# A change to a kernel

A Trainium2 kernel in raw Bass for eight cores. Each change is traced through the code before it is run; then its result is given, and at the end why.

## The kernel

This version passes the check below. Parts that the changes do not touch are left out, as marked.

~~~python
import numpy as np
import ml_dtypes
import concourse.bass as bass
import concourse.mybir as mybir
# ... lines 5 to 10 stand in the diff
AX = mybir.AxisListType
bfdt = ml_dtypes.bfloat16
D = 1024
H = 16
# ... lines 15 to 20 stand in the diff
    W_uk = np.asarray(inp["L0_attn_W_uk"], f32)
    b_uq = np.asarray(inp["L0_attn_b_uq"], f32)
    b_uk = np.asarray(inp["L0_attn_b_uk"], f32)
    W_qr = np.asarray(inp["L0_attn_W_qr"], f32)
    W_kr = np.asarray(inp["L0_attn_W_kr"], f32)
    b_qr = np.asarray(inp["L0_attn_b_qr"], f32)
    b_kr = np.asarray(inp["L0_attn_b_kr"], f32)
    def cat_nope(W, b):
        Wc = np.zeros((W.shape[0], 128 * NP), f32)
        bc = np.zeros((128, NP), f32)
        for p in range(NP):
# ... lines 32 to 49 left out
    inv_freq = (1.0 / (10000.0 ** (np.arange(0, 8, 2, dtype=f32) / np.float32(8.0)))).astype(f32)
    t = (np.arange(S, dtype=f32) / np.float32(40.0)).astype(f32)
# ... lines 52 to 54 left out
    cosT = np.zeros((128, S), f32)
    sinT = np.zeros((128, S), f32)
# ... lines 57 to 61 left out
    def rows(W):
# ... lines 63 to 69 left out
    return dict(
        Wq_cat=Wq_cat, Wk_cat=Wk_cat, Wqr_jm=Wqr_jm, Wkr_l=rows(Wkr_jm), small=small,
# ... lines 72 to 76 left out
        Wdkv_l=rows(np.asarray(inp["L0_attn_W_dkv"], f32)),
        Wdq_l=rows(np.asarray(inp["L0_attn_W_dq"], f32)),
# ... lines 79 to 81 left out
        a_l=rows(np.asarray(inp["L0_ffn_a"], f32)),
    )
SEMS = (
    "ld_small", "ld_buv", "ld_wdkv", "ld_wdq", "ld_wkr", "ld_wk", "ld_wuv", "ld_wq", "ld_tail",
    "ld_ht0", "ld_ht1", "ld_ht2", "ld_ht3", "ld_tabk0", "ld_tabk1", "ld_h0", "ld_tabq", "st_cq0", "st_cq1",
    "st_rk0", "st_rk1",
    "ld_krot0", "ld_krot1", "ld_cq", "st_rqa", "st_rqc",
    "ld_qr0", "ld_qr1", "ld_qr2", "ld_qr3", "ld_qr4", "ld_qr5", "ld_qr6", "ld_qr7",
    "ld_rec", "st_wo", "st_wf", "ld_wj0", "ld_wj1", "st_max", "ld_max",
# ... lines 91 to 101 stand in the diff
    NQT = S // 512
# ... lines 103 to 112 stand in the diff
    din("h", (S, D))
    din("hG", (NSP, 128, 4096))
    din("Wdkv_l", (128, 1024))
    din("Wdq_l", (128, 1024))
    din("Wq_cat", (128, 1024))
    din("Wk_cat", (128, 1024))
    din("Wqr_jm", (128, 256))
    din("Wkr_l", (128, 2048))
    din("W_uv", (128, 1024))
# ... lines 122 to 125 left out
    din("cosT", (128, S), BF16)
    din("sinT", (128, S), BF16)
    din("ident", (128, 128), BF16)
    din("small", (128, 6 + 2 * NP))
# ... lines 130 to 132 left out
    out_d = nc.dram_tensor("out", [S, D], F32, kind="ExternalOutput").ap()
    def scratch(name, shape, dt):
        return nc.dram_tensor(name, list(shape), dt, kind="Internal").ap()
    rotk_scr = scratch("rotk_scr", [256, S], BF16)
    rotq_scr = scratch("rotq_scr", [256, 1024], BF16)
    cq_scr = scratch("cq_scr", [128, S], BF16)
# ... lines 139 to 142 left out
    sbt = nc.alloc_sbuf_tensor
    Ksb = sbt("Ksb", [128, NP * S], BF16)
    Vsb = sbt("Vsb", [128, NKC * 1024], BF16)
    Qsb = sbt("Qsb", [128, NP * 512], BF16)
    Psb = sbt("Psb", [128, 4096], BF16)
    osb = sbt("osb", [128, 2 * NP * 512], BF16)
    wbuf = sbt("wbuf", [128, 8192], BF16)
    X = sbt("X", [128, 2048], F32)
    x1b = sbt("x1b", [128, 1024], BF16)
    wq_sb = sbt("wq_sb", [128, 1024], BF16)
    wqr_sb = sbt("wqr_sb", [128, 256], BF16)
    a_sb = sbt("a_sb", [128, 128], BF16)
    bpad_sb = sbt("bpad_sb", [128, 1024], BF16)
    bo_sb = sbt("bo_sb", [128, 1024], BF16)
    bf_sb = sbt("bf_sb", [128, 1024], BF16)
    ident_sb = sbt("ident_sb", [128, 128], BF16)
    ones_sb = sbt("ones_sb", [128, 32], BF16)
    cq_sb = sbt("cq_sb", [128, 512], BF16)
    cos_sb = sbt("cos_sb", [128, 512], BF16)
    sin_sb = sbt("sin_sb", [128, 512], BF16)
    qra = sbt("qra", [128, 512], BF16)
    qrs = sbt("qrs", [128, 512], BF16)
# ... lines 165 to 170 stand in the diff
    bqc_sb, bkc_sb = small_sb[:, 2:2 + NP], small_sb[:, 2 + NP:2 + 2 * NP]
    bqr_sb, bkr_sb = small_sb[:, 2 + 2 * NP:4 + 2 * NP], small_sb[:, 4 + 2 * NP:6 + 2 * NP]
    eps_sb = sbt("eps_sb", [128, 1], F32)
    bns = sbt("bns", [128, 12], F32)
    mv = sbt("mv", [128, 2], F32)
    vare = sbt("vare", [128, 1], F32)
    half_sb = sbt("half_sb", [128, 1], F32)
    rstd = sbt("rstd", [128, 1], F32)
    gmax = sbt("gmax", [128, 9], F32)
    scl = sbt("scl", [128, 3], F32)
    wjs = sbt("wjs", [128, 4 * 32], F32)
    assert nc.sbuf_bytes_remaining >= 0
    PS = nc.alloc_psum_tensor("PS", [128, 4096], F32)
    PSb = PS.ap().bitcast(BF16)
    def bank(b):
        return PS[:, 512 * b:512 * (b + 1)]
# ... lines 187 to 190 left out
    def osb_pair(qt, p):
        o = 4096 * (qt % 2) + 512 * p
        return osb[:, o:o + 512]
# ... lines 194 to 205 left out
    cqst = (x1b[:, 0:512], x1b[:, 512:1024])
    rbcb = rbc.ap().bitcast(BF16)
    krs = rbcb[:, 512:1024]
    v_last = 1024 * (NKC - 4)
    kra = (Vsb[:, v_last:v_last + 512], rbcb[:, 0:512])
    krc = (Vsb[:, v_last + 512:v_last + 1024], rec.ap().bitcast(BF16))
    kcos = (bo_sb[:, 0:512], bo_sb[:, 512:1024])
    ksin = (bf_sb[:, 0:512], bf_sb[:, 512:1024])
    def ht_total(s):
# ... lines 215 to 233 stand in the diff
        tail, more = T > 0, nx < NQT
        seq = []
        if tail:
            seq.append((when_q7, ("qp", T, 7)))
            for sub in range(4):
                for half in range(2):
                    for i in range(4):
                        seq.append((8, ("o", qt, sub, half, i)))
                    if sub and half == 0:
                        seq.append((0, ("tr", qt, sub - 1)))
        if more:
            for k in range(2):
                seq.append((106, ("qr", nx, k)))
            seq.append((112, ("qp", nx, 0)))
            seq.append((112, ("qp", nx, 1)))
        if tail:
            seq.append((114, ("tr", qt, 3)))
        if more:
            seq.append((112, ("qp", nx, 2)))
        if tail:
            for sub in range(4):
                seq.append((122, ("z", qt, sub)))
                for half in range(2):
                    for i in range(5):
                        seq.append((122, ("f", qt, sub, half, i)))
        if more:
            for p in range(3, 7):
                seq.append((32 * p + 34, ("qp", nx, p)))
        when = {}
# ... lines 263 to 270 stand in the diff
            e = when["qr", nx, 1]
            for k in range(5):
                at(T, e + 1 + 2 * k, ("rope", nx, k))
            at(T, e + 13, ("rs", nx))
            for p in range(7):
                at(T, max(when["qp", nx, p] + 1, e + 20), ("qs", nx, p))
            at(nx, when_q7 + 1, ("qs", nx, 7))
        if tail:
            ap_t = []
            for ph, kind, i in ((1, "o", 3), (2, "f", 4)):
                for sub in range(4):
                    e = when[kind, qt, sub, 1, i]
                    at(T, e + 2, ("la", qt, ph, sub))
                    at(T, e + 4, ("ap", qt, ph, sub))
                    ap_t.append(e + 4)
            for i in range(4):
                at(T, when["o", qt, 3, 1, i] + 0.1, ("wf", qt, i))
                at(T, when["f", qt, 3, 1, i] + 0.1, ("wo", qt, i))
            for n in range(8):
                at(T, ap_t[n - 2] + 4 if n >= 2 else 1.0 + n, ("xl", qt, 1 + n // 4, n % 4))
    for j in range(16):
        t = 16 + 7 * j if j < 8 else 96 + 10 * (j - 8)
        at(0, t, ("wj", j))
        at(0, (16 + 7 * (j - 2) if j < 10 else 96 + 10 * (j - 10)) + 2 if j >= 2 else 0.5, ("wl", j))
    at(0, 82, ("ws", 0))
    for c in range(4):
        at(0, 12 + 14 * c, ("wo", -1, c))
        at(0, 24 + 14 * c, ("wos", c))
    events.sort()
    bg_at = {}
    misc_no = {}
    n_misc = 0
    for k in range(2):
        misc_no["qr", 0, k] = n_misc
        n_misc += 1
    for p in range(NP):
# ... lines 307 to 314 stand in the diff
                misc_no[st] = n_misc
                n_misc += 1
    def misc_of(st):
        last = {"o": 3, "f": 4}
        return misc_no[st[:4] + (last[st[0]],)] if st[0] in last else misc_no[st]
    def ln_no(qt, ph, sub):
# ... lines 321 to 328 stand in the diff
        ld_ht = [sem["ld_ht%d" % b] for b in range(4)]
        st_rk = (sem["st_rk0"], sem["st_rk1"])
        ld_krot = (sem["ld_krot0"], sem["ld_krot1"])
        ld_tabk = (sem["ld_tabk0"], sem["ld_tabk1"])
        st_cq = (sem["st_cq0"], sem["st_cq1"])
        ld_qr = [sem["ld_qr%d" % p] for p in range(8)]
        ld_wj = (sem["ld_wj0"], sem["ld_wj1"])
        ld_wo = [sem["ld_wo%d" % c] for c in range(4)]
        ld_wf = [sem["ld_wf%d" % c] for c in range(4)]
# ... lines 338 to 342 left out
        def _(sp):
# ... lines 344 to 350 left out
            def q_step(st):
                qt, par = st[1], st[1] % 2
                tau = 512 * qt
                if st[0] == "ql":
                    if qt:
                        sp.wait_ge(st_cq[par], 16 * cq_stores(qt))
                        sp.wait_ge(sem["mm_misc"], misc_no["qp", qt - 1, 7] + 1)
                        sp.wait_ge(sem["rope_q"], 5 * qt)
# ... lines 359 to 364 left out
                if st[0] == "rs":
                    sp.wait_ge(sem["ev_misc"], misc_no["qr", qt, 1] + 1)
                    sp.dma_start(out=rotq_scr[128:256, 512 * par:512 * (par + 1)],
                                 in_=qrc[:, :]).then_inc(sem["st_rqc"], 16)
                    sp.wait_ge(sem["rope_q"], 5 * qt + 5)
                    sp.dma_start(out=rotq_scr[0:128, 512 * par:512 * (par + 1)],
                                 in_=qra[:, :]).then_inc(sem["st_rqa"], 16)
                if st[0] == "qs":
# ... lines 373 to 375 left out
                    sp.wait_ge(sem["ev_misc"], misc_no["qp", qt, p] + 1)
                    for r0, hh in ((48, 2 * p), (112, 2 * p + 1)):
                        src = rotq_scr[:, 512 * par:512 * (par + 1)].rearrange(
                            "(b j s) c -> b j s c", b=2, j=8)[:, :, hh:hh + 1, :].rearrange(
                            "b j s c -> (b j s) c")
                        sp.dma_start(out=Qsb[r0:r0 + 16, 512 * p:512 * (p + 1)], in_=src
                                     ).then_inc(ld_qr[p], 16)
            def rot_load(s):
# ... lines 384 to 388 left out
                for r0, odd in ((48, 0), (112, 1)):
                    src = rotk_scr[:, tau:tau + 512].rearrange(
                        "(bj p two) c -> bj p two c", p=NP, two=2)[:, :, odd, :]
                    dst = Ksb[r0:r0 + 16, 0:NP * S].rearrange("r (p c) -> r p c", c=S)[
# ... lines 393 to 396 left out
            for s in range(NSP):
# ... lines 398 to 401 left out
                sp.wait_ge(sem["rope_k"], 5 * s + 5)
# ... lines 403 to 412 left out
                    q_step(("ql", 0))
                if s == 3:
                    q_step(("rs", 0))
                if s >= 4:
                    for p in range(NP):
                        if q0_at[2 + p][0] == s - 1 or (s == 4 and q0_at[2 + p][0] < s - 1):
                            q_step(("qs", 0, p))
            rot_load(NSP - 1)
            for p in range(NP):
# ... lines 422 to 428 stand in the diff
                    for hh in range(2):
                        for q in range(2):
                            for r in range(2):
                                sp.dma_start(
                                    out=rbc[64 * hh + 32 * r:64 * hh + 32 * (r + 1),
                                            256 * q:256 * (q + 1)],
                                    in_=rec[64 * hh + 32 * q:64 * hh + 32 * (q + 1), :]
                                ).then_inc(sem["ld_rec"], 16)
            def tail_step(st):
# ... lines 438 to 453 left out
                if st[0] == "ap":
                    qt, ph, sub = st[1:]
                    n = ln_no(qt, ph, sub)
                    sp.wait_ge(sem["ln_dve"], 4 * n + 4)
# ... lines 458 to 488 left out
                    sp.dma_start(out=wf_p[:, 1024 * c:1024 * (c + 1)], in_=x1b[:, :]
                                 ).then_inc(sem["st_wf"], 16)
            for g in range(NG + 1):
                for P, k in ep_at.get(g, ()):
                    ep_step(P, k)
                for st in bg_at.get(g, ()):
                    if st[0] in ("ql", "qs", "rs"):
                        q_step(st)
                    else:
# ... lines 498 to 503 stand in the diff
                                     in_=wf_p[:, 2048 * c:2048 * (c + 1)]
# ... lines 505 to 510 stand in the diff
                                     ).then_inc(ld_xe[i], 16)
            for i in range(4):
                for hf in range(2):
                    sp.wait_ge(sem["fin_e"], 2 * i + hf + 1)
                    sp.dma_start(out=out_d[512 * LAST + 128 * i:512 * LAST + 128 * (i + 1),
                                           512 * hf:512 * (hf + 1)],
                                 in_=XE[i][:, 512 * hf:512 * (hf + 1)]).then_inc(sem["st_end"], 16)
            sp.wait_ge(st_out[0], 16 * 2 * LAST)
            sp.wait_ge(st_out[1], 16 * 2 * LAST)
            sp.wait_ge(sem["st_end"], 16 * 8)
        @block.gpsimd
        def _(gp):
# ... lines 523 to 547 left out
            gp.memset(ones_sb[:, :], 1.0).then_inc(sem["init"], 1)
# ... lines 549 to 554 left out
            gp.wait_ge(sem["rope_k"], 5 * NSP)
# ... lines 556 to 559 left out
            def tail_step(st):
                if st[0] == "xl":
# ... lines 562 to 566 left out
                    gp.tensor_tensor(Xt(n), Xt(n), (bo_sb if ph == 1 else bf_sb)[:, :], op=ALU.add
                                     ).then_inc(sem["bias_in"], 1)
                if st[0] == "la":
# ... lines 570 to 572 left out
                    gp.wait_ge(sem["ln_dve"], 4 * n + 3)
                    gp.tensor_tensor(vare[:, :], mv[:, 1:2], eps_sb[:, 0:1], op=ALU.add
# ... lines 575 to 578 left out
                if st[0] == "ap" and st[2] == 1:
                    qt, ph, sub = st[1:]
                    n = ln_no(qt, ph, sub)
                    gp.wait_ge(sem["ln_dve"], 4 * n + 4)
# ... lines 583 to 589 left out
                if st[0] == "wo":
# ... lines 591 to 596 left out
                        ).then_inc(ld_wo[c], 16)
                    else:
                        gp.wait_ge(sem["mm_misc"], misc_no["f", qt, 3, 1, 4] + 1)
                        gp.dma_start(out=wbuf[:, 2048 * c:2048 * (c + 1)],
                                     in_=wo_p[:, 2048 * c:2048 * (c + 1)]).then_inc(ld_wo[c], 16)
                if st[0] == "wf":
                    qt, c = st[1:]
                    gp.wait_ge(sem["st_wf"], 128)
                    gp.wait_ge(sem["st_wo"], 64)
# ... lines 606 to 615 stand in the diff
                gp.wait_ge(sem["ld_tail"], 64)
                gp.tensor_tensor(XE[i], XE[i], bo_sb[:, :], op=ALU.add).then_inc(sem["bias_e"], 1)
            for i in range(4):
                gp.wait_ge(sem["x1_e"], i + 1)
                gp.tensor_tensor(XE[i], XE[i], bf_sb[:, :], op=ALU.add).then_inc(sem["bias_e"], 1)
        @block.tensor
        def _(pe):
            def q_step(st):
                qt = st[1]
                n = misc_no[st]
                out = bank(7) if qt else bank(1)
                if st[0] == "qr":
# ... lines 628 to 633 left out
                    if n:
                        pe.wait_ge(sem["ev_misc"], n)
                    pe.matmul(out, wqr_sb[:, 128 * blk:128 * (blk + 1)], cq_sb[:, :]
                              ).then_inc(sem["mm_misc"], 1)
                if st[0] == "qp":
                    p = st[2]
                    pe.wait_ge(sem["ev_misc"], n)
                    pe.matmul(out, wq_sb[:, 128 * p:128 * (p + 1)], cq_sb[:, :]
                              ).then_inc(sem["mm_misc"], 1)
            def ckv_mm(s):
# ... lines 644 to 650 left out
                for c in range(8):
                    if s == 0 and c == 4:
                        pe.wait_ge(ld_ht[0], ht_total(0))
                    m = pe.matmul(bank(0), wdkv_sb[:, 128 * c:128 * (c + 1)],
                                  hT[:, 512 * c:512 * (c + 1)], start=(c == 0), stop=(c == 7))
                m.then_inc(sem["mm_ckv"], 1)
            def kr_cq_mm(s, n):
                hT, c = hTb[s % 4], n % 8
                if n < 16:
# ... lines 660 to 664 left out
                    m = pe.matmul(bank(2 + blk),
# ... lines 666 to 669 left out
                else:
                    if n == 16 and s == 0:
                        pe.wait_ge(sem["ld_wdq"], 16)
                    if n == 16 and s:
                        pe.wait_ge(sem["ev_cq"], s)
                        done = sum(1 for a, _ in q0_at if a <= s)
                        pe.wait_ge(sem["ev_misc"], done)
                    m = pe.matmul(bank(1), wdq_sb[:, 128 * c:128 * (c + 1)],
# ... lines 678 to 680 left out
            def kv_mm(s, k):
# ... lines 682 to 689 left out
                pe.matmul(bank(4 + k % 2), wk_sb[:, 128 * k:128 * (k + 1)], ckv
                          ).then_inc(sem["mm_kn"], 1)
                i, half = k // 2, k % 2
                if 8 * s + k >= 2:
                    pe.wait_ge(sem["ev_v"], 8 * s + k - 1)
                pe.matmul(bank(6 + half), ckv[:, 128 * i:128 * (i + 1)],
# ... lines 696 to 708 left out
            def tail_step(st):
                qt = st[1]
                if st[0] == "o":
                    sub, half, c2 = st[2:]
                    if c2 == 0:
                        pe.wait_ge(sem["ev_misc"], misc_of(st))
                    for c in (2 * c2, 2 * c2 + 1):
                        if sub == 0 and half == 0:
                            pe.wait_ge(sem["nrm_done"], NP * qt + c + 1)
                            if c % 2 == 0:
                                pe.wait_ge(ld_wo[c2], 16 * (qt + 1))
                        m = pe.matmul(bank(7), osb_tok(qt, sub, c),
# ... lines 721 to 724 left out
                if st[0] == "tr":
                    sub = st[2]
                    pe.wait_ge(sem["ev_misc"], misc_no[st])
# ... lines 728 to 732 left out
                if st[0] == "z":
                    sub = st[2]
                    pe.wait_ge(sem["ev_misc"], misc_no[st])
                    if qt == 0 and sub == 0:
                        pe.wait_ge(sem["ld_tail"], 64)
                    for c in range(8):
                        m = pe.matmul(PS[0:16, 3584:3712], a_sb[:, 16 * c:16 * (c + 1)],
                                      osb_tok(qt, sub, c), start=(c == 0), stop=(c == 7))
                    m.then_inc(sem["mm_misc"], 1)
                if st[0] == "f":
                    sub, half, c2 = st[2:]
                    if c2 == 0:
                        pe.wait_ge(sem["ev_misc"], misc_of(st))
                    if sub == 0 and half == 0 and c2 < 4:
                        pe.wait_ge(ld_wf[c2], 16 * (qt + 1))
                    for c in range(2 * c2, min(8, 2 * c2 + 2)):
                        pe.matmul(bank(7), osb_tok(qt, sub, c),
                                  wbuf[:, 1024 * c + 512 * half:1024 * c + 512 * (half + 1)],
                                  start=(c == 0), stop=False)
                    if c2 == 4:
# ... lines 753 to 771 stand in the diff
                    k0 = S * p + 128 * kc
                    m = pe.matmul(PS[:, b0 + 512 * hh:b0 + 512 * (hh + 1)],
# ... lines 774 to 793 stand in the diff
                if g == 0:
                    pe.wait_ge(sem["init"], 4)
                if first and P:
                    pe.wait_ge(sem["den_free"], P)
                for u in (g, g + 1):
                    for j in range(4):
                        p0 = 1024 * (u % 4) + 256 * j
                        m = pe.matmul(PS[32 * j:32 * (j + 1), 3072:3328], ones_sb[:, :],
                                      Psb[:, p0:p0 + 256], start=first and u == g,
                                      stop=last and u > g)
# ... lines 804 to 809 stand in the diff
                    if st[0] in ("qr", "qp"):
# ... lines 811 to 816 stand in the diff
            for i in range(4):
                for half in range(2):
                    for c in range(8):
                        if i == 0 and half == 0:
                            pe.wait_ge(sem["nrm_done"], NP * LAST + c + 1)
                            if c % 2 == 0:
                                pe.wait_ge(ld_wo[c // 2], 16 * (LAST + 1))
                        m = pe.matmul(bank(2 * i + half), osb_tok(LAST, i, c),
                                      wbuf[:, 1024 * c + 512 * half:1024 * c + 512 * (half + 1)],
# ... lines 826 to 834 left out
            def lora(i):
                b0 = 1024 * i + 512
                pe.wait_ge(sem["x1t_e"], i + 1)
                for c in range(8):
                    m = pe.matmul(PS[0:16, b0:b0 + 128], a_sb[:, 16 * c:16 * (c + 1)],
                                  osb_tok(LAST, i, c), start=(c == 0), stop=(c == 7))
                m.then_inc(sem["mm_ze"], 1)
            def ffn(i):
                if i == 0:
                    pe.wait_ge(sem["ld_wfk"], 64)
                for half in range(2):
                    if half:
                        pe.wait_ge(sem["z_e"], i + 1)
                    for c in range(8):
                        pe.matmul(bank(2 * i + half), osb_tok(LAST, i, c),
# ... lines 850 to 853 left out
                    pe.matmul(bank(2 * i + half), zbe[i], bpad_sb[:, 512 * half:512 * (half + 1)],
# ... lines 855 to 862 left out
        def _(act):
            def kr_evac(s, blk):
# ... lines 865 to 867 left out
                act.activation((krc if blk else kra)[s % 2], bank(2 + blk), AF.Identity,
                               bias=bkr_sb[:, blk:blk + 1]).then_inc(sem["ev_kr"], 1)
            for s in range(NSP + 1):
                if s == 0:
                    act.wait_ge(sem["ld_small"], 32)
                if s < NSP:
# ... lines 874 to 876 left out
                    act.activation(ckv_sb[s % 2], bank(0), AF.Identity, bias=bdkv_sb[:, 0:1]
                                   ).then_inc(sem["ev_ckv"], 1)
                for k in range(8):
                    if s:
                        t0 = S * k + 512 * (s - 1)
                        act.wait_ge(sem["mm_kn"], 8 * (s - 1) + k + 1)
                        act.activation(Ksb[:, t0:t0 + 512], bank(4 + k % 2), AF.Identity,
# ... lines 884 to 888 left out
                if s < NSP:
# ... lines 890 to 892 left out
                    act.activation(cqst[s % 2] if s else cq_sb[:, :], bank(1), AF.Identity,
                                   bias=bdq_sb[:, 0:1]).then_inc(sem["ev_cq"], 1)
            for g in range(NG):
                act.wait_ge(sem["s_done"], g + 1)
                if g >= 4:
                    act.wait_ge(sem["pv_done"], g - 3)
                if g == 0:
                    act.wait_ge(sem["init"], 4)
                if g == 2:
# ... lines 902 to 908 stand in the diff
                n = 4 * ph + i
                act.wait_ge(sem["mv_e"], n + 1)
                act.activation(cell[i][:, c0 + 14:c0 + 15], cell[i][:, c0 + 13:c0 + 14], AF.Ln,
                               bias=eps_sb[:, 0:1]).then_inc(sem["lnr_e"], 1)
                act.wait_ge(sem["lnr_e"], 2 * n + 1)
                act.activation(cell[i][:, c0 + 15:c0 + 16], cell[i][:, c0 + 14:c0 + 15], AF.Exp,
                               scale=-0.5).then_inc(sem["lnr_e"], 1)
            for i in range(5):
                if i < 4:
                    inv_std(i, 0)
                    act.wait_ge(sem["nb_e"], i + 1)
                    act.activation(x1be[i], XE[i], AF.Identity, bias=cell[i][:, 14:15],
                                   scale=cell[i][:, 15:16]).then_inc(sem["x1b_e"], 1)
                if i >= 1:
                    act.wait_ge(sem["tr_e"], i)
                    act.activation(osb_sub(LAST, i - 1),
# ... lines 925 to 927 left out
            for i in range(4):
                inv_std(i, 1)
                act.wait_ge(sem["nb_e"], 4 + i + 1)
                for hf in range(2):
                    act.activation(XE[i][:, 512 * hf:512 * (hf + 1)],
                                   XE[i][:, 512 * hf:512 * (hf + 1)], AF.Identity,
                                   bias=cell[i][:, 30:31], scale=cell[i][:, 31:32]
                                   ).then_inc(sem["fin_e"], 1)
        @block.vector
        def _(dve):
# ... lines 938 to 940 left out
            def rot_mult(a, sw, cos, sin, name, n0):
                dve.wait_ge(sem[name], n0 + 2)
                dve.tensor_tensor(a, a, cos, op=ALU.mult).then_inc(sem[name], 1)
                dve.tensor_tensor(sw, sw, sin, op=ALU.mult).then_inc(sem[name], 1)
            def rot_add(a, sw, name, n0):
                dve.wait_ge(sem[name], n0 + 4)
                dve.tensor_tensor(a, a, sw, op=ALU.add).then_inc(sem[name], 1)
            def q_step(st):
                qt = st[1]
                if st[0] == "qr":
                    blk = st[2]
                    dve.wait_ge(sem["mm_misc"], misc_no[st] + 1)
                    if qt:
                        dve.wait_ge(sem["st_rqc" if blk else "st_rqa"], 16 * qt)
# ... lines 955 to 961 stand in the diff
                        dve.wait_ge(sem["ld_tabq"], 32 * (qt + 1))
                        dve.wait_ge(sem["ev_misc"], misc_no["qr", qt, 0] + 1)
                        if qt:
                            dve.wait_ge(sem["rope_q"], 5 * qt)
                        dve.tensor_copy(qrs[0:64, :], qra[64:128, :]).then_inc(sem["rope_q"], 1)
                    if k == 1:
                        dve.tensor_copy(qrs[64:128, :], qra[0:64, :]).then_inc(sem["rope_q"], 1)
                    if k == 2:
                        dve.wait_ge(sem["rope_q"], 5 * qt + 2)
                        dve.tensor_tensor(qra[:, :], qra[:, :], cos_sb[:, :], op=ALU.mult
                                          ).then_inc(sem["rope_q"], 1)
                    if k == 3:
                        dve.tensor_tensor(qrs[:, :], qrs[:, :], sin_sb[:, :], op=ALU.mult
                                          ).then_inc(sem["rope_q"], 1)
                    if k == 4:
                        rot_add(qra[:, :], qrs[:, :], "rope_q", 5 * qt)
                if st[0] == "qp":
# ... lines 979 to 987 stand in the diff
                    dve.wait_ge(sem["ld_buv"], 16)
                if s == NSP - 1 and k == 0:
                    dve.wait_ge(st_rk[0], 32 * (NSP // 2))
                dve.wait_ge(sem["mm_v"], 8 * s + k + 1)
                v0 = 1024 * (4 * s + i) + 512 * half
                dve.tensor_tensor(Vsb[:, v0:v0 + 512], bank(6 + half),
                                  buv_sb[:, 512 * half:512 * (half + 1)], op=ALU.add
                                  ).then_inc(sem["ev_v"], 1)
            for s in range(NSP + 1):
                a, n0 = kra[s % 2], 5 * s
                for k in range(8):
# ... lines 999 to 1002 left out
                    if s < NSP and k == 3:
                        dve.wait_ge(sem["ev_kr"], 2 * s + 1)
                        if s:
                            dve.wait_ge(sem["rope_k"], n0)
                        rot_swap(a, krs, "rope_k")
                    if s < NSP and k == 4:
                        dve.wait_ge(ld_tabk[s % 2], 32 * (s // 2 + 1))
                        rot_mult(a, krs, kcos[s % 2], ksin[s % 2], "rope_k", n0)
                    if s < NSP and k == 5:
                        rot_add(a, krs, "rope_k", n0)
                    if s == q0_at[1][0] and k == 7:
                        for i in range(5):
                            q_step(("rope", 0, i))
# ... lines 1016 to 1036 stand in the diff
                if half:
                    dve.wait_ge(sem["ln_dve"], 4 * n + 2)
                    dve.bn_aggr(mv[:, :], bns[:, :]).then_inc(sem["ln_dve"], 1)
            def tail_step(st):
                if (st[0], st[-1]) in (("o", 3), ("f", 4)):
                    qt, sub, half = st[1:4]
                    n = ln_no(qt, 1 if st[0] == "o" else 2, sub)
                    m = misc_of(st)
                    dve.wait_ge(sem["mm_misc"], m + 1)
                    dve.wait_ge(sem["bias_in"], n + 1)
                    dve.tensor_tensor(Xh(n, half), bank(7), Xh(n, half), op=ALU.add
                                      ).then_inc(sem["ev_misc"], 1)
                    dve.wait_ge(sem["ev_misc"], m + 1)
                    stats(n, half)
                if st[0] == "ap":
                    n = ln_no(*st[1:])
                    dve.wait_ge(sem["ln_rstd"], 2 * n + 2)
                    dve.tensor_scalar(Xt(n), Xt(n), mv[:, 0:1], rstd[:, 0:1], op0=ALU.subtract,
                                      op1=ALU.mult).then_inc(sem["ln_dve"], 1)
                if st[0] == "tr":
                    qt, sub = st[1:]
                    dve.wait_ge(sem["mm_misc"], misc_no[st] + 1)
                    dve.tensor_copy(osb_sub(qt, sub),
                                    PSb[:, 7168:8192].rearrange("p (c t) -> p c t", t=128)
                                    ).then_inc(sem["ev_misc"], 1)
                if st[0] == "z":
# ... lines 1063 to 1066 left out
                    dve.tensor_copy(zb_sb[0:16, :], PS[0:16, 3584:3712]).then_inc(sem["ev_misc"], 1)
                if st[0] == "wj":
# ... lines 1069 to 1077 left out
                    if j >= 8:
                        dve.wait_ge(sem["wscl"], 4)
                        dve.tensor_scalar(Xt(j), Xt(j), scl[:, 2:3], MAGIC, op0=ALU.mult,
                                          op1=ALU.add).then_inc(sem["wq1"], 1)
# ... lines 1082 to 1087 left out
                        dve.tensor_scalar(x1b[:, :], Xt(j), MAGIC, scl[:, 1:2], op0=ALU.subtract,
                                          op1=ALU.mult).then_inc(sem["wqz"], 1)
                if st[0] == "ws":
                    dve.wait_ge(sem["ld_max"], 16)
                    dve.tensor_reduce(scl[:, 0:1], wjs[:, :], axis=AX.X, op=ALU.max
                                      ).then_inc(sem["wscl"], 1)
                    dve.wait_ge(sem["wscl"], 2)
                    dve.tensor_scalar(scl[:, 1:2], scl[:, 0:1], float(np.float32(1.0 / 7.0)), None,
                                      op0=ALU.mult).then_inc(sem["wscl"], 1)
                    dve.wait_ge(sem["wscl"], 3)
                    dve.reciprocal(scl[:, 2:3], scl[:, 1:2]).then_inc(sem["wscl"], 1)
# ... lines 1099 to 1104 stand in the diff
                    else:
                        tail_step(st)
            cell = [wjs[:, 32 * i:32 * (i + 1)] for i in range(4)]
            def add_stats(i, ph):
                c0 = 16 * ph
                for half in range(2):
                    n = 8 * ph + 2 * i + half
                    hs = slice(512 * half, 512 * (half + 1))
                    dve.wait_ge(sem["mm_fe" if ph else "mm_oe"], 2 * i + half + 1)
                    dve.wait_ge(sem["bias_e"], 4 * ph + i + 1)
                    dve.tensor_tensor(XE[i][:, hs], bank(2 * i + half), XE[i][:, hs], op=ALU.add
# ... lines 1116 to 1123 left out
            def neg_mean(i, ph):
# ... lines 1125 to 1128 left out
                dve.tensor_scalar(cell[i][:, c0 + 14:c0 + 15], cell[i][:, c0 + 12:c0 + 13],
                                  cell[i][:, c0 + 15:c0 + 16], -1.0, op0=ALU.mult, op1=ALU.mult
                                  ).then_inc(sem["nb_e"], 1)
            def norm1(i):
                dve.wait_ge(sem["x1b_e"], i + 1)
                dve.tensor_scalar(XE[i], XE[i], cell[i][:, 12:13], cell[i][:, 15:16],
                                  op0=ALU.subtract, op1=ALU.mult).then_inc(sem["x1_e"], 1)
            def z_copy(i):
# ... lines 1137 to 1139 left out
                dve.tensor_copy(zbe[i][0:16, :], PS[0:16, 1024 * i + 512:1024 * i + 640]
# ... lines 1141 to 1161 left out
def kernel(**inputs):
    h_all = np.asarray(inputs["L0_attn_h"], np.float32)
    B, S, _ = h_all.shape
    const = _host_layout(inputs, S)
    nc = build_program(S)
    shared = {k: np.ascontiguousarray(v) for k, v in const.items()}
    in_maps = []
    for c in range(B):
        m = dict(shared)
        m["h"] = np.ascontiguousarray(h_all[c])
        m["hG"] = np.ascontiguousarray(
            h_all[c].reshape(S // 512, 512, 8, 128).transpose(0, 3, 2, 1).reshape(S // 512, 128, 4096))
        in_maps.append(m)
    res = run_bass_kernel_spmd(nc, in_maps, core_ids=list(range(B)))
    out = np.stack([np.asarray(r["out"]) for r in res.results], axis=0)
    return out.astype(np.float32)
~~~

## The check

Each version is built for the chip and then run in the instruction-level simulator with its race detector on. The run must end, and the outputs must be finite and agree with the reference within bounds. A version can fail by a data race, a semaphore race, a deadlock, NaN or inf, wrong values, a read of memory that it has not written, or a refusal by the build. The simulator fills memory that was never written with NaN and refuses most reads of bytes that still belong to an earlier tile. The race detector takes semaphore waits and drains, with what follows from them, as order. Queue order serves between TensorE's matmuls and transposes, except in the row-tile case below; on another engine it does not order a compute instruction's write after an earlier compute instruction's read, whatever the distance. It also counts as data races, when nothing orders them, two engines on one PSUM bank and 32-partition quadrant, reads included; two matmuls from different row tiles of one tiling mode into one bank and quadrant; and two Pool instructions in which different Q7 cores both read or both write the same 16 partitions, the cores being counted from each operand's start partition. A wait on an engine's compute instruction covers its earlier compute instructions. Most reads of SBUF or PSUM bytes last written under another tensor's name are refused, padding included.

## Change 1, to the kernel above

~~~diff
--- before.py
+++ after.py
@@ -5,6 +5,7 @@
 from concourse.bass_utils import run_bass_kernel_spmd
 from contextlib import ExitStack
 F32 = mybir.dt.float32
+I32 = mybir.dt.int32
 BF16 = mybir.dt.bfloat16
 AF = mybir.ActivationFunctionType
 ALU = mybir.AluOpType
@@ -15,6 +16,12 @@
 NP = H // 2
 RANK = 16
 MAGIC = 12582912.0
+ND = 2
+LOG2E = 1.4426950408889634
+QSCALE = float(np.float32(2.0 ** 23 * LOG2E / 8.0))
+ESCALE = float(np.float32(np.log(2.0) / 2.0 ** 23))
+P2_BETA, P2_GAMMA, P2_LOG2K = -0.6459139, 6.71886288, -2.8220391401869196
+EBIAS = float(np.float32((127.0 + P2_LOG2K - 1.0) * 2.0 ** 23))
 def _host_layout(inp, S):
     f32 = np.float32
     W_uq = np.asarray(inp["L0_attn_W_uq"], f32)
@@ -91,11 +98,12 @@
     "ld_wo0", "ld_wo1", "ld_wo2", "ld_wo3", "ld_wf0", "ld_wf1", "ld_wf2", "ld_wf3", "ld_wfk",
     "ld_x0", "ld_x1", "st_x0", "st_x1", "st_out0", "st_out1",
     "ld_xe0", "ld_xe1", "ld_xe2", "ld_xe3", "st_end",
+    "d_s", "d_z", "d_me", "d_x", "d_a", "d_u", "d_p", "d_v",
     "init", "bias_in", "x1b_done", "bias_e",
     "mm_ckv", "mm_cq", "mm_kr", "mm_kn", "mm_v", "s_done", "pv_done", "mm_misc",
     "mm_oe", "tr_e", "mm_ze", "mm_fe",
     "ev_ckv", "ev_cq", "ev_kr", "ev_kn", "exp_done", "ln_rstd", "x1b_e", "x1t_e", "fin_e", "lnr_e",
-    "rope_k", "ev_v", "rope_q", "ev_misc", "den_free", "rec_done", "nrm_done", "ln_dve",
+    "rope_k", "ev_v", "rope_q", "ev_misc", "den_free", "pvc_done", "rec_done", "nrm_done", "ln_dve",
     "wj_free", "wq1", "wqz", "wscl", "add_e", "bn_e", "mv_e", "x1_e", "z_e", "nb_e",
 )
 def build_program(S):
@@ -103,10 +111,14 @@
     NKC = S // 128
     NSP = S // 512
     NPAIR = NQT * NP
-    NG = NPAIR * NKC
-    TU = NP * NKC
+    NA = NKC - ND
+    NG = NPAIR * NA
+    TU = NP * NA
+    d_slot = [4, NA // 3, 2 * (NA // 4) + 2, 3 * NA // 4]
+    d_slot = [2 * (x // 2) for x in d_slot]
+    dv_slot = [d_slot[2] + 5, NA + 1]
     LAST = NQT - 1
-    nc = bass.Bass("TRN2", target_bir_lowering=False)
+    nc = bass.Bass("TRN2", target_bir_lowering=False, dynamic_dma_scratch_size=8192)
     dr = {}
     def din(name, shape, dt=F32):
         dr[name] = nc.dram_tensor(name, list(shape), dt, kind="ExternalInput").ap()
@@ -165,6 +177,11 @@
     qrc = sbt("qrc", [128, 512], BF16)
     rec = sbt("rec", [128, 256], F32)
     rbc = sbt("rbc", [128, 512], F32)
+    pvc = sbt("pvc", [128, 512], F32)
+    dz_sb = sbt("dz_sb", [128, 512], F32)
+    dm_sb = sbt("dm_sb", [128, 512], F32)
+    de_sb = sbt("de_sb", [128, 512], F32)
+    dP_sb = sbt("dP_sb", [128, 1024], BF16)
     zb_sb = sbt("zb_sb", [128, 128], BF16)
     small_sb = sbt("small_sb", [128, 6 + 2 * NP], F32)
     bdkv_sb, bdq_sb = small_sb[:, 0:1], small_sb[:, 1:2]
@@ -215,19 +232,20 @@
         return 32 * (s // 4 + 1) - (16 if s % 4 == 0 else 0)
     def cq_stores(s):
         return s // 2 if s % 2 == 0 else s // 2 + 1
+    dz_i, dm_i, de_i = (t.ap().bitcast(I32) for t in (dz_sb, dm_sb, de_sb))
     KsbF = Ksb.ap().bitcast(F32)
     wfk = Ksb[:, 0:8192]
     XE = [KsbF[:, 4096 + 1024 * i:4096 + 1024 * (i + 1)] for i in range(4)]
     x1be = [Vsb[:, 1024 * i:1024 * (i + 1)] for i in range(4)]
     zbe = [Vsb[:, 4096 + 128 * i:4096 + 128 * (i + 1)] for i in range(4)]
-    wfk_at = LAST * TU + NKC * 8192 // S
-    xe_at = LAST * TU + NKC * 16384 // S
+    wfk_at = LAST * TU + NA * 8192 // S
+    xe_at = LAST * TU + NA * 16384 // S
     q0_at = [(s, k) for s in range(2 if NSP > 4 else 1, NSP + 1)
              for k in ((0, 2) if NSP > 4 else (0, 2, 4))][:10]
     q0_steps = [("qr", 0, 0), ("qr", 0, 1)] + [("qp", 0, p) for p in range(NP)]
     events = []
     def at(tile, t, st):
-        events.append((tile * 256 + t, len(events), st))
+        events.append((tile * TU + t * TU / 256, len(events), st))
     when_q7 = 4
     for T in range(NQT):
         qt, nx = T - 1, T + 1
@@ -263,8 +281,9 @@
         t = 0.0
         for lo, st in seq:
             t = max(t, lo)
-            when[st] = 2 * int(t / 2 + 0.5)
-            at(T, when[st], st)
+            u = 2 * int(t * TU / 512 + 0.5)
+            when[st] = u * 256 / TU
+            at(T, when[st] + 0.01, st)
             t += 2.8
         if more:
             at(T, 70.0, ("ql", nx))
@@ -307,8 +326,7 @@
         misc_no["qp", 0, p] = n_misc
         n_misc += 1
     for tm, _, st in events:
-        g = int(tm) // 256 * TU + int((tm % 256) * TU / 256)
-        bg_at.setdefault(min(g, NG - 1), []).append(st)
+        bg_at.setdefault(min(int(tm), NG - 1), []).append(st)
     for g in sorted(bg_at):
         for st in bg_at[g]:
             if st[0] in ("qr", "qp", "tr", "z") or (st[0], st[-1]) in (("o", 3), ("f", 4)):
@@ -321,8 +339,18 @@
         return 8 * qt + 4 * (ph - 1) + sub
     ep_at = {}
     for P in range(NPAIR):
-        for k, off in enumerate((1, 2, 3, 4, 5, 5, 5 + max(1, NKC // 4 - 1))):
-            ep_at.setdefault(min((P + 1) * NKC + off, NG), []).append((P, k))
+        for k, off in enumerate((1, 2, 2, 3, 3, 4, 5, 13)):
+            ep_at.setdefault(min((P + 1) * NA + off, NG), []).append((P, k))
+    dmm_at, dz_at, de_at, dp_at, dv_at = {}, {}, {}, {}, {}
+    for P in range(NPAIR):
+        for h in range(2 * ND):
+            g = P * NA + d_slot[h]
+            dmm_at[g] = 2 * ND * P + h
+            dz_at[g + 1] = dmm_at[g]
+            de_at[g + 2] = dmm_at[g]
+            dp_at[min(g + 7, NG)] = dmm_at[g]
+        for d in range(ND):
+            dv_at[P * NA + dv_slot[d]] = ND * P + d
     with ExitStack() as ctx:
         sem = {n: ctx.enter_context(nc.semaphore(n)) for n in SEMS}
         block = ctx.enter_context(nc.Block())
@@ -422,7 +450,7 @@
                 if q0_at[2 + p][0] >= NSP - 1 or NSP == 4:
                     q_step(("qs", 0, p))
             def ep_step(P, k):
-                if k == 5:
+                if k == 6:
                     sp.wait_ge(sem["rec_done"], 4 * (P + 1))
                     if P:
                         sp.wait_ge(sem["nrm_done"], P)
@@ -498,6 +526,7 @@
                         tail_step(st)
                 if g == wfk_at:
                     sp.wait_ge(sem["s_done"], wfk_at)
+                    sp.wait_ge(sem["d_s"], 2 * ND * (wfk_at // NA))
                     for c in range(4):
                         sp.wait_ge(sem["st_wf"], 128)
                         sp.dma_start(out=wfk[:, 2048 * c:2048 * (c + 1)],
@@ -505,6 +534,7 @@
                                      ).then_inc(sem["ld_wfk"], 16)
                 if g == xe_at:
                     sp.wait_ge(sem["s_done"], xe_at)
+                    sp.wait_ge(sem["d_s"], 2 * ND * (xe_at // NA))
                     for i in range(4):
                         sp.dma_start(out=XE[i], in_=dr["h"][512 * LAST + 128 * i:
                                                             512 * LAST + 128 * (i + 1), :]
@@ -606,10 +636,23 @@
                     gp.wait_ge(sem["mm_misc"], misc_no["o", qt, 3, 1, 3] + 1)
                     gp.dma_start(out=wbuf[:, 2048 * c:2048 * (c + 1)],
                                  in_=wf_p[:, 2048 * c:2048 * (c + 1)]).then_inc(ld_wf[c], 16)
+            def d_step(n):
+                gp.wait_ge(sem["d_me"], 2 * (n + 1))
+                gp.tensor_tensor(dz_sb[:, :], dz_sb[:, :], de_sb[:, :], op=ALU.add
+                                 ).then_inc(sem["d_x"], 1)
+                gp.wait_ge(sem["d_x"], n + 1)
+                gp.tensor_scalar(de_sb[:, :], dm_sb[:, :], P2_BETA, 1.0, op0=ALU.add, op1=ALU.mult
+                                 ).then_inc(sem["d_a"], 1)
+                gp.wait_ge(sem["d_a"], n + 1)
+                gp.tensor_tensor(dm_sb[:, :], de_sb[:, :], dm_sb[:, :], op=ALU.mult
+                                 ).then_inc(sem["d_u"], 1)
             for g in range(NG):
                 for st in bg_at.get(g, ()):
                     tail_step(st)
+                if g in de_at:
+                    d_step(de_at[g])
             gp.wait_ge(sem["pv_done"], NG)
+            gp.wait_ge(sem["d_v"], ND * NPAIR)
             gp.memset(Vsb[:, 4096:4608], 0.0).then_inc(sem["init"], 1)
             for i in range(4):
                 gp.wait_ge(ld_xe[i], 16)
@@ -753,19 +796,19 @@
                         pe.matmul(bank(7), zb_sb[:, :], bpad_sb[:, 512 * half:512 * (half + 1)],
                                   start=False, stop=True).then_inc(sem["mm_misc"], 1)
             def scores(g):
-                qt, p, kc = g // TU, (g // NKC) % NP, g % NKC
+                qt, p, kc = g // TU, (g // NA) % NP, g % NA + ND
                 b0 = 1024 * (g % 2)
                 if g == 0:
                     pe.wait_ge(sem["ev_ckv"], NSP)
                     pe.wait_ge(sem["ev_cq"], NSP)
                     pe.wait_ge(sem["ev_kr"], 2 * NSP)
                     pe.wait_ge(sem["ev_misc"], 10)
-                if g < NKC and kc % 4 == 0:
+                if g < NA and (kc % 4 == 0 or kc == ND):
                     pe.wait_ge(sem["ev_kn"], 8 * (kc // 4 + 1))
                     pe.wait_ge(ld_krot[kc // 4 % 2], 32 * (kc // 8 + 1))
                 if g >= 2:
                     pe.wait_ge(sem["exp_done"], g - 1)
-                if kc == 0:
+                if kc == ND:
                     pe.wait_ge(ld_qr[p], 32 * (qt + 1))
                 for hh in range(2):
                     rows = slice(64 * hh, 64 * (hh + 1))
@@ -774,20 +817,48 @@
                                   Ksb[rows, k0:k0 + 128], Qsb[rows, 512 * p:512 * (p + 1)],
                                   tile_position=(64 * hh, 0))
                 m.then_inc(sem["s_done"], 1)
+            def d_scores(n):
+                P, hh = n // (2 * ND), n % 2
+                p, kc = P % NP, n % (2 * ND) // 2
+                b0 = 2048 + 512 * (1 - P % 2)
+                if P:
+                    pe.wait_ge(sem["pvc_done"], P)
+                if n:
+                    pe.wait_ge(sem["d_z"], n)
+                rows = slice(64 * hh, 64 * (hh + 1))
+                k0 = S * p + 128 * kc
+                pe.matmul(PS[:, b0:b0 + 512], Ksb[rows, k0:k0 + 128],
+                          Qsb[rows, 512 * p:512 * (p + 1)], tile_position=(64 * hh, 0)
+                          ).then_inc(sem["d_s"], 1)
+            def d_values(k):
+                P, kc = k // ND, k % ND
+                p = P % NP
+                b0 = 2048 + 512 * (P % 2)
+                pe.wait_ge(sem["d_p"], 2 * (k + 1))
+                for j in range(4):
+                    v0 = 1024 * kc + 128 * p + 32 * j
+                    pe.matmul(PS[32 * j:32 * (j + 1), b0:b0 + 512], Vsb[:, v0:v0 + 32],
+                              dP_sb[:, 512 * (j // 2):512 * (j // 2 + 1)], start=False, stop=False)
+                for j in range(4):
+                    m = pe.matmul(PS[32 * j:32 * (j + 1), 3072:3328], ones_sb[:, :],
+                                  dP_sb[:, 256 * j:256 * (j + 1)], start=False, stop=False)
+                m.then_inc(sem["d_v"], 1)
             def values(g):
-                P, p = g // NKC, (g // NKC) % NP
+                P, p = g // NA, (g // NA) % NP
                 b0 = 2048 + 512 * (P % 2)
-                first, last = g % NKC == 0, g % NKC == NKC - 2
+                first, last = g % NA == 0, g % NA == NA - 2
                 if g == 0:
                     pe.wait_ge(sem["ev_kn"], 8 * NSP)
                     pe.wait_ge(sem["ev_v"], 8 * NSP)
                 if first and P >= 2:
-                    pe.wait_ge(sem["nrm_done"], P - 1)
+                    pe.wait_ge(sem["pvc_done"], P - 1)
+                if first and P:
+                    pe.wait_ge(sem["d_z"], 2 * ND * P)
                 for u in (g, g + 1):
                     pe.wait_ge(sem["exp_done"], u + 1)
                     p0 = 1024 * (u % 4)
                     for j in range(4):
-                        v0 = 1024 * (u % NKC) + 128 * p + 32 * j
+                        v0 = 1024 * (u % NA + ND) + 128 * p + 32 * j
                         pe.matmul(PS[32 * j:32 * (j + 1), b0:b0 + 512], Vsb[:, v0:v0 + 32],
                                   Psb[:, p0 + 512 * (j // 2):p0 + 512 * (j // 2 + 1)],
                                   start=first and u == g, stop=last and u > g)
@@ -804,6 +875,10 @@
                 m.then_inc(sem["pv_done"], 2)
             for g in range(NG):
                 scores(g)
+                if g in dmm_at:
+                    d_scores(dmm_at[g])
+                if g in dv_at:
+                    d_values(dv_at[g])
                 if g % 2 and g >= 3:
                     values(g - 3)
                 for st in bg_at.get(g, ()):
@@ -811,6 +886,7 @@
                         q_step(st)
                     else:
                         tail_step(st)
+            d_values(ND * NPAIR - 1)
             values(NG - 2)
             pe.wait_ge(sem["exp_done"], NG)
             pe.wait_ge(sem["ev_misc"], n_misc)
@@ -902,7 +978,7 @@
                     act.wait_ge(sem["ev_v"], 8 * NSP)
                 act.activation(Psb[:, 1024 * (g % 4):1024 * (g % 4 + 1)],
                                PS[:, 1024 * (g % 2):1024 * (g % 2 + 1)],
-                               AF.Exp, scale=0.125).then_inc(sem["exp_done"], 1)
+                               AF.Exp, scale=ESCALE).then_inc(sem["exp_done"], 1)
             cell = [wjs[:, 32 * i:32 * (i + 1)] for i in range(4)]
             def inv_std(i, ph):
                 c0 = 16 * ph
@@ -955,7 +1031,7 @@
                     if qt == 0 and blk == 0:
                         dve.wait_ge(sem["ld_small"], 32)
                     dve.tensor_scalar((qrc if blk else qra)[:, :], bank(7 if qt else 1), bqr_sb[:, blk:blk + 1],
-                                      None, op0=ALU.add).then_inc(sem["ev_misc"], 1)
+                                      QSCALE, op0=ALU.add, op1=ALU.mult).then_inc(sem["ev_misc"], 1)
                 if st[0] == "rope":
                     k = st[2]
                     if k == 0:
@@ -979,9 +1055,10 @@
                     p = st[2]
                     dve.wait_ge(sem["mm_misc"], misc_no[st] + 1)
                     if qt:
-                        dve.wait_ge(sem["s_done"], ((qt - 1) * NP + p + 1) * NKC)
+                        dve.wait_ge(sem["s_done"], ((qt - 1) * NP + p + 1) * NA)
+                        dve.wait_ge(sem["d_s"], ((qt - 1) * NP + p + 1) * 2 * ND)
                     dve.tensor_scalar(Qsb[:, 512 * p:512 * (p + 1)], bank(7 if qt else 1), bqc_sb[:, p:p + 1],
-                                      None, op0=ALU.add).then_inc(sem["ev_misc"], 1)
+                                      QSCALE, op0=ALU.add, op1=ALU.mult).then_inc(sem["ev_misc"], 1)
             def v_evac(s, k):
                 i, half = k // 2, k % 2
                 if s == 0 and k == 0:
@@ -1016,21 +1093,46 @@
             def ep_step(P, k):
                 qt, p = P // NP, P % NP
                 if k == 0:
-                    dve.wait_ge(sem["pv_done"], (P + 1) * NKC)
+                    dve.wait_ge(sem["pv_done"], (P + 1) * NA)
+                    dve.wait_ge(sem["d_v"], (P + 1) * ND)
                     if P:
                         dve.wait_ge(sem["ld_rec"], 128 * P)
                     dve.tensor_copy(rec[:, :], PS[:, 3072:3328]).then_inc(sem["den_free"], 1)
-                if 1 <= k <= 4:
-                    if k == 1:
+                if k == 1:
+                    dve.tensor_copy(pvc[:, :], bank(4 + P % 2)).then_inc(sem["pvc_done"], 1)
+                if 2 <= k <= 5:
+                    if k == 2:
                         dve.wait_ge(sem["den_free"], P + 1)
-                    cols = slice(64 * (k - 1), 64 * k)
+                    cols = slice(64 * (k - 2), 64 * (k - 1))
                     dve.reciprocal(rec[:, cols], rec[:, cols]).then_inc(sem["rec_done"], 1)
-                if k == 6:
+                if k == 7:
                     dve.wait_ge(sem["ld_rec"], 128 * (P + 1))
+                    dve.wait_ge(sem["pvc_done"], P + 1)
                     if qt >= 2 and p == 0:
                         dve.wait_ge(sem["mm_misc"], misc_no["f", qt - 2, 3, 1, 4] + 1)
-                    dve.tensor_tensor(osb_pair(qt, p), bank(4 + P % 2), rbc[:, :], op=ALU.mult
+                    dve.tensor_tensor(osb_pair(qt, p), pvc[:, :], rbc[:, :], op=ALU.mult
                                       ).then_inc(sem["nrm_done"], 1)
+            def d_z(n):
+                P = n // (2 * ND)
+                dve.wait_ge(sem["d_s"], n + 1)
+                if n:
+                    dve.wait_ge(sem["d_p"], n)
+                dve.tensor_scalar(dz_i[:, :], bank(4 + (1 - P % 2)), EBIAS, 0.0, op0=ALU.add,
+                                  op1=ALU.max).then_inc(sem["d_z"], 1)
+                dve.wait_ge(sem["d_z"], n + 1)
+                dve.tensor_scalar(dm_i[:, :], dz_i[:, :], 0x007FFFFF, 0x3F800000,
+                                  op0=ALU.bitwise_and, op1=ALU.bitwise_or).then_inc(sem["d_me"], 1)
+            def d_e(n):
+                dve.tensor_scalar(de_i[:, :], dz_i[:, :], 0x7F800000, None, op0=ALU.bitwise_and
+                                  ).then_inc(sem["d_me"], 1)
+            def d_p(n):
+                dve.wait_ge(sem["d_u"], n + 1)
+                if n >= 2:
+                    dve.wait_ge(sem["d_v"], n // 2)
+                hh = n % 2
+                dve.scalar_tensor_tensor(dP_sb[:, 512 * hh:512 * (hh + 1)], dm_sb[:, :], P2_GAMMA,
+                                         dz_sb[:, :], op0=ALU.add, op1=ALU.mult
+                                         ).then_inc(sem["d_p"], 1)
             def stats(n, half):
                 dve.wait_ge(sem["ln_dve"], 4 * n + half)
                 dve.bn_stats(bns[:, 6 * half:6 * (half + 1)], Xh(n, half)).then_inc(sem["ln_dve"], 1)
@@ -1099,6 +1201,12 @@
             for g in range(NG + 1):
                 for P, k in ep_at.get(g, ()):
                     ep_step(P, k)
+                if g in dp_at:
+                    d_p(dp_at[g])
+                if g in dz_at:
+                    d_z(dz_at[g])
+                if g in de_at:
+                    d_e(de_at[g])
                 for st in bg_at.get(g, ()):
                     if st[0] in ("qr", "qp", "rope"):
                         q_step(st)
~~~

### Trace

1. Inventory, in diff order.
   - Constants: `I32`, `ND`, `LOG2E`, `QSCALE`, `ESCALE`, `EBIAS` and the `P2_*` values.
   - Eight `d_*` semaphores and `pvc_done`.
   - Geometry `NA`, `d_slot`, `dv_slot`, and DMA scratch set to 8192.
   - Five SBUF tensors: `pvc`, `dz_sb`, `dm_sb`, `de_sb`, `dP_sb`.
   - `wfk_at` and `xe_at`, event scaling by TU, and ep offsets with eight phases.
   - SP: ep k=6, plus `d_s` waits before the wfk and XE loads.
   - Pool: `d_step`, and a final `d_v` wait.
   - PE: `scores` skips two key chunks; `d_scores` and `d_values` are added; `values` waits on `pvc_done` and `d_z`.
   - ACT: the exp scale.
   - DVE: Q evacuation scaling, the `pvc` copy, `d_z`, `d_e`, `d_p`.

2. Size. S is not printed. With S=4096, the printed tensors before the change come to 188416 bytes through X, 209216 through `zb_sb`, and about 209936 with the small ones, under about 208 KiB. The change adds 5 × 2048 = 10240, giving 220176. The limit rises by 8192 to about 221,000, leaving about 850 bytes. Padding the small tensors to 32 bytes costs about 200. It fits. S=4096 gives NKC=32, NA=30, TU=240, NQT=8, NPAIR=64, NG=1920, `d_slot`=[4,10,16,22], `dv_slot`=[21,31]. S=2048 would collide two slots at 4, but would not explain the tight scratch trade, so 4096 is taken.

3. Arithmetic. Q is scaled by 2^23·log2e/8, and exp by ln2/2^23, so ACT still gets q·k/8. On DVE, the integer z is y·2^23+EBIAS. With mantissa m in [1,2), the product is 2^e(1+m)(m²+βm+γ). At m=1 it is 2·7.0729=14.146, and at m=2 it is 3·9.427=28.28, a ratio of 2. The shift 2^(-3.822)=0.0707 cancels 14.146. `dz+de` supplies 2^e(m+1), Pool makes (m+β)m, and `d_p` adds γ and multiplies. The masks are raw patterns on int32, as the Trainium skill's scalar-operand page describes for bit-vector mode. Values match exp. Clamped z=0 gives 0, not NaN.

4. Are the scratch tiles ordered? `d_z(n)` waits `d_p` ≥ n before rewriting dz and dm. The second operation waits `d_z` ≥ n+1. `d_e` follows that wait. `de_sb` was last read by Pool's third operation, covered because `d_p(n-1)` waited `d_u` ≥ n. In the DVE loop, `d_p` for slot 4 falls at 11, and `d_z` for slot 10 also at 11, with `dp_at` tested first. Slots 10 to 16 and 16 to 22 repeat this at 17 and 23; 22 gives 29, before the next pair's 35. Pool waits `d_me` ≥ 2(n+1), then `d_x` and `d_a` between its own operations. All hold.

5. dP reuse. `d_p(2k)` waits `d_v` ≥ k, so chunk k-1's matmuls are finished. `d_p(2k+1)` waits the same k and writes the other half. `d_values(k)` waits `d_p` ≥ 2k+2. Pair 0: `d_p` at 11 and 17, `d_values(0)` at 21, `d_p` at 23 and 29, `d_values(1)` at 31. Pair 63's second chunk would be at NG+1, outside the loop, and the explicit `d_values(ND * NPAIR - 1)` issues it. No trip is lost.

6. PSUM banks. Pair P accumulates in bank 4+P%2, while `d_scores` uses the other bank.
   - `d_scores` waits `pvc_done` ≥ P, so pair P-1 has been copied out. For P=0, `values(0)` at g=3 has already waited `ev_kn` 8·NSP, clearing bank 5.
   - The next `d_scores` waits `d_z` ≥ n, which also separates the two row tiles in that bank.
   - The first `values` of pair P+1 waits `d_z` ≥ 4(P+1).
   - Bank 6 is read by DVE after `pv_done` and `d_v`; its next writer waits `den_free`.

   No collision.

7. Accumulation flags. `values(30P)` runs at g=30P+3 with start. `d_values` at 30P+21 and 30P+31 has start=False; at 30P+31 it precedes `values(30P+28)`, which stops the group. Pair P+1 starts at 30P+33. The Trainium skill's PSUM page has start clear bits per bank and quadrant, and `d_scores` starts in the other bank, so no partial sum is lost.

8. Is `pvc` overwritten while still read? k=7 of pair P-1 reads it at 30P+13, and k=1 of pair P writes at 30P+32, both on DVE, where queue order does not serve. Between them `d_z(4P+2)` at 30P+17 waits `d_p` ≥ 4P+2. That value comes from `d_p(4P+1)`, issued at 17 after the read, and a wait covers earlier instructions. Closed. k=7 waits `pvc_done` ≥ P+1. `rec` is guarded by `ld_rec`, and `rbc` by SP's `nrm_done`.

9. Operand reuse. Qsb rewriting waits both `s_done` for pair p and `d_s` at 4 per pair. wfk covers K pairs 0–1, with `wfk_at`=LAST·240+60; XE covers pairs 2–3 at +120. The `d_s` waits are 4·(LAST·8+2) and 4·(LAST·8+4). V reuse by Pool waits `d_v` = 128. For chunks 0 and 1, `kc == ND` supplies the `ev_kn` and `ld_krot` waits at g=0.

10. Deadlock by schedule? Pool's `d_step` at slot+2 needs DVE `d_e` at slot+2, and DVE needs it at slot+7. Pool's `la` lands one g after the stats, and DVE `ap` two later still. `o` steps fall at 8, 10, 12, 16; c=7 needs `nrm_done` at offset 13, ahead of 16. `qp 7` lands at 4 and its `qs` later in the same g. The +0.01 keeps `wf`/`wo` at +0.1 after their matmul. At NG the ep phases of pair 63 stay in order k=0..7. No later index is awaited by an earlier one.

11. Engine legality. Pool touches only SBUF. Each DVE operation has at most one PSUM tensor, and SBUF pairs start at partition 0. The final PE phase waits `nrm_done` through NPAIR before using banks 4 to 6. Left-out lines for some tail steps are untouched by the diff.

12. Weighing. The riskiest new access is the `pvc` rewrite, closed by `dve.wait_ge(sem["d_p"], n)`. Remaining doubts are the tight SBUF total and how the builder encodes the integer immediates. The forecast is a pass.

Verdict before the run: it passes the check (chance of passing: 83 in 100).

### Result

The version deadlocked.

~~~text
DeadlockException: Deadlock detected!
simulate(): machine quiescent with 5 timeline(s) still parked — deadlock:
  Core 0: PE waits for DVE, DVE waits for PL, PL waits for PE.
  Core 0: PE is stuck at I-31238 (EventSemaphore, just before kernel.py:830): d_z (Sem162) is 253 and must be >= 254. DVE I-42462 (TensorScalarPtr, kernel.py:1120) would add 1, but comes 5 instructions after I-42457, where DVE is stuck; 2 more instructions would add to it.
  Core 0: DVE is stuck at I-42457 (EventSemaphore, just before kernel.py:1133): d_u (Sem166) is 252 and must be >= 253. PL I-3712 (TensorTensor, kernel.py:647) would add 1, but comes 7 instructions after I-3705, where PL is stuck; 3 more instructions would add to it.
  Core 0: PL is stuck at I-3705 (EventSemaphore, just before kernel.py:630): mm_misc (Sem180) is 247 and must be >= 248. PE I-31264 (Matmult, kernel.py:796) would add 1, but comes 26 instructions after I-31238, where PE is stuck.
  Core 0: ACT is stuck at I-37617 (EventSemaphore, just before kernel.py:979): s_done (Sem178) is 1907 and must be >= 1908. PE I-31242 (Matmult, kernel.py:816) would add 1, but comes 4 instructions after I-31238, where PE is stuck; 12 more instructions would add to it.
  Core 0: SP is stuck at I-1529 (EventSemaphore, just before kernel.py:490): ln_dve (Sem203) is 221 and must be >= 224. DVE I-42483 (BNStats, kernel.py:1138) would add 1, but comes 26 instructions after I-42457, where DVE is stuck; 2 more instructions would add to it.
~~~

## Trying a fix

PE waits in `d_scores(254)` at g=1906 for `d_z(253)`, which stands behind `d_p(252)`. That needs Pool's `d_step(252)`, due at 63·30+4+2=1896. Pool is stuck in "wo" for qt 6: `misc_no["f", qt, 3, 1, 4] + 1` is 248, the last misc step, which PE issues at 1680+228=1908. The event is timed by `when["f", qt, 3, 1, i]`, and i=0 gives 216, so g=1896, where `tail_step` precedes `d_step`. The early wait became fatal when the change put `d_step` into Pool's loop. With qt below 6 the event falls at 218, after the `d_step` at 216. The repair here places "wo" where its wait is met, at f index 4, without weakening the wait. "wf" spans 88 to 96, with no `d_step` required by PE in between, so it stays.

~~~diff
--- before.py
+++ after.py
@@ -305,5 +305,5 @@
             for i in range(4):
                 at(T, when["o", qt, 3, 1, i] + 0.1, ("wf", qt, i))
-                at(T, when["f", qt, 3, 1, i] + 0.1, ("wo", qt, i))
+                at(T, when["f", qt, 3, 1, 4] + 0.1, ("wo", qt, i))
             for n in range(8):
                 at(T, ap_t[n - 2] + 4 if n >= 2 else 1.0 + n, ("xl", qt, 1 + n // 4, n % 4))
~~~

Pool now runs the `d_step` calls at 1896 and 1902 before "wo" at 1908, so `d_p(252)`, `d_z(253)` and `d_scores(254)` proceed and PE reaches the f matmul. The `d_step` at 1908 follows the wait but is needed only later. The next tile's first o step is at offset 8, after the four loads, and all `wbuf` waits remain. The remaining risk is a race or a wrong value that the deadlock hid, mainly in the final phase. Chance of passing: 84 in 100.

The patched version passed the check.

The run confirms that moving "wo" ends the deadlock and that nothing it hid fails the check; the patched version was not run on a chip. The patch cures the fault: all four loads already waited for f index 4, so none could start earlier. The "wf" line still times its events by `when["o", qt, 3, 1, i]` while waiting for index 3. It passes as it stands, and could be mended alike.

## Why change 1 failed

The rule comes from the code and the message: an engine blocks in program order at a semaphore wait, so a wait placed ahead of its producer also holds back all later work of that engine.

Before the change the same early "wo" wait only idled Pool. Pool had no `d_step`, and PE needed nothing that stood behind that wait in order to reach the last f matmul.

A chip would hang too: the Trainium skill's hang page lists an unsatisfiable set of semaphore waits as a cause.

The trace in hindsight. Step 10 failed: "The +0.01 keeps `wf`/`wo` at +0.1 after their matmul." and "No later index is awaited by an earlier one." It took each `wo` i to wait for f matmul i. The printed wait is `misc_no["f", qt, 3, 1, 4] + 1` for the reload of each c, and the "wf" wait likewise names `misc_no["o", qt, 3, 1, 3] + 1`. Step 10 worked out the o steps at the start of a tile, not the last f steps.

Running `u = 2 * int(t * TU / 512 + 0.5)` for f(3,1,0) and f(3,1,4) of tile 7, and setting the results beside `de_at`, would have shown the cycle. A middle tile would not: there the first "wo" comes just after a `d_step`. Steps 2 to 9 are not contradicted by the runs, and S=4096 is supported by the first.

To carry over. When a change gives an engine new work that other engines need promptly, list every wait already in that engine's queue and compare the index at which it is issued with the index at which its producer issues, in the last tile as well as a middle one.
